# Gated cross-attention block with two routed mixture-of-experts feed-forward layers

A Trainium2 kernel in Tile, and a series of changes to it. Each change is traced through the code, then its result is given.

The kernel keeps 16 token tiles `xs` in SBUF, applies a first gated stage, and runs a first expert layer whose output rows go to `y_dram` and are fetched back by indirect DMA. Real attention for the last 64 tokens of each sequence, a second routing and a second expert layer follow. Work is written as Python generators, and `in_steps` interleaves them by the entries of `ORDER` and `FIRST_ORDER`, so these strings fix the traced order. In the part driven by `ORDER`, `manual_schedule` makes all five engines follow that order, while tracked dependences supply the waits between engines. Tiles of one tag share a few slots: the `ps` tags `g`, `u` and `o` have two each, and the fetched rows of tag `yk` have seven.

## The inputs

The reference program's inputs, by name, type and shape:

~~~text
x: float32 [4, 512, 512]
ctx_2048: float32 [4, 64, 512]
itok_Sx4_0_63: int32 [512, 4]
g_xattn: float32 [2]
g_ffn: float32 [2]
L0_xattn_desc_router: float32 [64, 512]
L0_xattn_W_q: float32 [512, 512]
L0_xattn_b_q: float32 [512]
L0_ffn_gate_w: float32 [32, 512]
L0_ffn_bias: float32 [32]
L0_ffn_w_gate: float32 [32, 256, 512]
L0_ffn_w_up: float32 [32, 256, 512]
L0_ffn_w_down: float32 [32, 512, 256]
L0_ffn_sg: float32 [256, 512]
L0_ffn_su: float32 [256, 512]
L0_ffn_sd: float32 [512, 256]
L1_ffn_router_w: float32 [8, 512]
L1_ffn_gate_w: float32 [8, 512, 352]
L1_ffn_up_w: float32 [8, 512, 352]
L1_ffn_down_w: float32 [8, 352, 512]
L1_ffn_s_gate_w: float32 [512, 704]
L1_ffn_s_gate_b: float32 [704]
L1_ffn_s_up_w: float32 [512, 704]
L1_ffn_s_up_b: float32 [704]
L1_ffn_s_down_w: float32 [704, 512]
L1_ffn_s_down_b: float32 [512]
~~~

## The kernel

This version passes the check below. Parts that the changes do not touch are left out, as marked.

~~~python
import math
from contextlib import ExitStack
import concourse.bass as bass
import concourse.tile as tile
from concourse import mybir
from concourse._compat import with_exitstack
from concourse.masks import make_identity
F32 = mybir.dt.float32
I32 = mybir.dt.int32
AF = mybir.ActivationFunctionType
ALU = mybir.AluOpType
AX = mybir.AxisListType
PSUM = bass.MemoryType.PSUM
DRAM = bass.MemoryType.DRAM
P = 128
B, S, D = 4, 512, 512
T = B * S
NT = T // P
TB = S // P
DC = D // P
N = 64
KSET = 4
HEADS = 16
HD = D // HEADS
# ... lines 25 to 27 left out
HC = CAP - P
NT2 = 3 * E0 // 2
YS = 2 * CAP + 1
NS = E0 // 2 * YS
E1, I1 = 8, 352
NT4 = (2 * T + E1 * (P - 1)) // P
NTS = 2 * T // P + E1 // 2
NCOL4 = E1 * T // P
ALL = 9
FETCH = [K0] * ALL + [5, 4, 3, 3, 3, 2, 2]
NROW = 9
ORDER = """
e3 s*9 e3*2 s*6 e3 k s*2 e3 s e3 s e3 k s e3 s*4 e2 s*2 q s*4 e2 n0 a0 a1 e2 s*5 n0*4 s*3 e2 t0*4 a0 l0 s*2 a0
e2*2 s*2 e2*2 a1 a0 s*4 n1 a1 l0 d0 n1*4 d0 s*2 l0 t1*4 d0 s*4 a0 d0 a0 a1 d0 l1 s*4 d0 l1 d0*2 a1 l1 a1 s*4 d0*2
d1 n3 n2 d1 n3*4 n2*4 d1 r0*2 d1 t3*4 l3 d1 r0 d1 l3*2 t2*4 l2 d1*2 r0*2 l2*2 d1*2 r0*4 r1 p r1 p d2 r1*3 d2 p*3
d2 r1*4 d2*3 w*2 p d2*4 d3 p d3 p*2 d3*8
"""
FIRST_ORDER = """
c0*4 c1*2 b0*2 f0 c1 f0*2 m0 c1 f1 j m0*2 b1 c2*2 f1 j f1 c2 m1*2 b1 m1 c2 j c2*4 n0 h0 t0 h0*3 f2 h0 t0*2 h0
f2 h0 t0 j t0*2 f2 m2 h0 m2 t0*2 m2*3 n1 h1 e0 h1*2 g0*2 h1*3 t1 r0 t1*2 h1*2 e0*2 t1 e0 t1*2 r0 e0 r0 t1*2
g1*2 e0 r0*2 r1*4 o e1 e0 j e1*2 e0 o*2 e1 j o e1 r1 o e1*3 o*2
"""
NYK = 7
AHEAD = [3, 7, 0, 4, 8, 6, 2, 5, 1]
NAHEAD = 22
LATE = """
3 3 7 7 11 11 15 0 0 0 4 4 4 8 3 7 11 15 8 8 8 12 12 12 5 5 5 5 1 1 1 1 9 9 9 9 9 13 13 13
6 6 6 2 2 2 10 10 10 14 2 6 10 14
"""
NW = 3
NW0 = 4
WROW = 2 * DC * I1
FROM = 43
IS = [2 * P + P // 2, 3 * P]
GROUPS = [[TB * b + g for b in range(B)] for g in range(TB)]
EARLY = 2
PLACE = {t: (g, j) for g, ts in enumerate(GROUPS) for j, t in enumerate(ts)}
EPS = 1e-5
BIG = 3.0e38
SENT = -3.3e38
HIT = 3.3e38
EXP = [1.000000032258689, 0.4999999419164143, 0.16666430800008777, 0.041668004726484326,
       0.008374195651311374, 0.0013843606757282282]
ATANH = [2.0000000079251326, 0.6666631453227477, 0.4002491838338203, 0.2796046659571802,
         0.28179035143824765]
@with_exitstack
def flamingo_gated(
    ctx: ExitStack,
    tc: tile.TileContext,
    x, xT, ctxs, kblk, vblk, itok, g_xattn, g_ffn,
    descT, w_q, b_q,
    gate0T, bias0, wgu0, wd0, wsgu0, wsd0,
    gate1T, wgu1, wd1, wsgu1a, wsgu1b, wsd1, sgb1, sub1, sdb1,
    out,
):
    nc = tc.nc
    V, A, G, PE = nc.vector, nc.scalar, nc.gpsimd, nc.tensor
    const = ctx.enter_context(tc.tile_pool(name="const", bufs=1))
    dram = ctx.enter_context(tc.tile_pool(name="dram", bufs=1, space=DRAM))
    sm = ctx.enter_context(tc.tile_pool(name="sm", bufs=2))
    work = ctx.enter_context(tc.tile_pool(name="work", bufs=2))
    ps_t = ctx.enter_context(tc.tile_pool(name="ps_t", bufs=2, space=PSUM))
    ps = ctx.enter_context(tc.tile_pool(name="ps", bufs=2, space=PSUM))
    h_dram = dram.tile([T, D + E0], F32, name="h_dram")
    y_dram = dram.tile([NS + P, D], F32, name="y_dram")
    cnt_dram = dram.tile([(NT + 1) * E0, P], F32, name="cnt_dram")
    h4_dram = dram.tile([T, D], F32, name="h4_dram")
    slot_dram = dram.tile([E1 * T, 2], F32, name="slot_dram")
    y4_dram = dram.tile([2 * T, D], F32, name="y4_dram")
    xs = [const.tile([P, D], F32, name=f"x{t}") for t in range(NT)]
    lnT = [const.tile([P, DC, S], F32, name=f"lnT{g}") for g in range(B)]
    descT_sb = const.tile([P, DC, N], F32, name="descT_sb")
    nc.sync.dma_start(out=descT_sb, in_=descT)
    wq_sb = []
    for ec in range(DC):
        wq = work.tile([P, D], F32, name=f"wq{ec}", tag="row", bufs=NROW)
        nc.sync.dma_start(out=wq, in_=w_q[ec * P : (ec + 1) * P, :])
        wq_sb.append(wq)
    itok_sb = const.tile([P, TB, KSET], I32, name="itok_sb")
    nc.sync.dma_start(out=itok_sb, in_=itok.rearrange("(s p) k -> p s k", p=P))
    bq_sb = const.tile([P, DC], F32, name="bq_sb")
    nc.sync.dma_start(out=bq_sb, in_=b_q)
    gx = const.tile([P, 2], F32, name="gx")
    nc.sync.dma_start(out=gx, in_=g_xattn.partition_broadcast(P))
    gf = const.tile([P, 2], F32, name="gf")
    nc.sync.dma_start(out=gf, in_=g_ffn.partition_broadcast(P))
    ctx_sb = const.tile([P, B // 2, D], F32, name="ctx_sb")
    gate0_sb = const.tile([P, DC, E0], F32, name="gate0_sb")
    bias0_sb = const.tile([P, E0], F32, name="bias0_sb")
    gate1_sb = const.tile([P, DC, E1], F32, name="gate1_sb")
# ... lines 118 to 131 left out
    ident = const.tile([P, P], F32, name="ident")
    make_identity(nc, ident)
    ones = const.tile([P, P], F32, name="ones")
    V.memset(ones, 1.0)
    tri = const.tile([P, P], F32, name="tri")
# ... lines 137 to 140 left out
    inv_n = const.tile([P, P], F32, name="inv_n")
    V.memset(inv_n, 1.0 / N)
    tokid = const.tile([P, NT], I32, name="tokid")
    G.iota(tokid, pattern=[[P, NT]], base=0, channel_multiplier=1)
    tok1 = const.tile([P, NT], F32, name="tok1")
    G.tensor_scalar(tok1, tokid, 1.0, None, ALU.add)
    scope12 = ExitStack()
    sm12 = scope12.enter_context(tc.tile_pool(name="sm12", bufs=1))
    tri1 = sm12.tile([P, P], F32, name="tri1")
    G.tensor_tensor(tri1, tri, ident, ALU.add)
    ident2 = sm12.tile([P, N], F32, name="ident2")
    G.tensor_tensor(ident2, ident[:, :N], ident[:, N:], ALU.add)
    iota_i = sm12.tile([P, N], I32, name="iota_i")
    G.iota(iota_i, pattern=[[1, N]], base=0, channel_multiplier=0)
    iota_f = sm12.tile([P, N], F32, name="iota_f")
    G.tensor_copy(iota_f, iota_i)
    NQ = NT2 // 3
    slot_no = const.tile([P, NQ, 3], F32, name="slot_no")
# ... lines 159 to 163 left out
    odd = const.tile([P, NQ, 3], F32, name="odd")
# ... lines 165 to 167 left out
    expert_i = sm12.tile([P, NQ, 3], I32, name="expert_i")
    G.iota(expert_i, pattern=[[2, NQ], [0, 3]], base=0, channel_multiplier=0)
    expert = const.tile([P, NQ, 3], F32, name="expert")
    G.tensor_copy(expert, expert_i)
    G.tensor_tensor(expert, expert, odd, ALU.add)
    neg4e = const.tile([P, NQ, 3], F32, name="neg4e")
    G.tensor_scalar(neg4e, expert, -float(P // E0), None, ALU.mult)
    zrow_i = sm12.tile([P, NQ, 2], I32, name="zrow_i")
    G.iota(zrow_i, pattern=[[-YS, NQ], [-2 * CAP, 2]], base=NS, channel_multiplier=1)
    zrow = sm12.tile([P, NQ, 2], F32, name="zrow")
    G.tensor_copy(zrow, zrow_i)
    way = sm12.tile([P, NQ, 2], F32, name="way")
    G.memset(way, -1.0)
    G.memset(way[:, :, 1], 1.0)
    wall = const.tile([P, NW, WROW + 3 * D], F32, name="wall")
# ... lines 183 to 186 left out
    def rsqrt_near(y, w, a):
        q = w[1]
        V.tensor_scalar(y.bitcast(I32), a.bitcast(I32), -0.5, 1597463007.0, ALU.mult, ALU.add)
        V.tensor_tensor(w[0], y, y, ALU.mult)
        V.tensor_tensor(w[0], w[0], a, ALU.mult)
        V.tensor_scalar(q, w[0], 0.375, -1.25, ALU.mult, ALU.add)
        V.tensor_tensor(q, q, w[0], ALU.mult)
        V.scalar_tensor_tensor(y, q, 1.875, y, ALU.add, ALU.mult)
    def rsqrt(a, n, tag):
        y = sm.tile([P, n], F32, name=f"rs_{tag}", tag=f"rs_{n}")
        w = sm.tile([P, 2, n], F32, name=f"rw_{tag}", tag=f"rw_{n}")
        rsqrt_near(y, (w[:, 0], w[:, 1]), a)
        w = w[:, 0]
        V.tensor_tensor(w, y, y, ALU.mult)
        V.scalar_tensor_tensor(w, w, -0.5, a, ALU.mult, ALU.mult)
        V.scalar_tensor_tensor(y, w, 1.5, y, ALU.add, ALU.mult)
        return y
# ... lines 204 to 215 left out
    def exp_neg(e, a, n, tag):
        m = sm.tile([P, n], F32, name=f"em_{tag}", tag=f"em_{tag}")
        q = sm.tile([P, n], F32, name=f"eq_{tag}", tag=f"eq_{tag}")
        exp_parts(e, a, m, q)
    def transposed(dst, src, name, part=slice(0, P)):
        pt = ps_t.tile([P, DC, P], F32, name=name, tag="pt")
        for c in range(DC):
            PE.transpose(pt[:, c, :], src[:, c * P : (c + 1) * P], ident)
        A.copy(dst, pt[:, :, part])
    def top_picks(s, k, width, v8, rep, mr):
        n = s.shape[1]
        for j in range(n):
            V.max(out=v8[:, j, :], in_=s[:, j, :width])
        V.tensor_copy(rep[:, :, :k], v8[:, :, :k])
        for j in range(n):
            V.match_replace(
                out=mr[:, j, :], in_to_replace=rep[:, j, :], in_values=s[:, j, :], imm_value=HIT
            )
    before = ExitStack()
    ENG = mybir.EngineType
    before.enter_context(tc.manual_schedule(engines={ENG.PE, ENG.DVE, ENG.Activation}))
    inv_sqrt_d = 1.0 / math.sqrt(D)
    NP = 2 * TB
    def tiles2(p):
        return [GROUPS[2 * p + a][k] for k in range(B) for a in range(2)]
    zero = work.tile([P, D], F32, name="zero", tag="row", bufs=NROW)
    G.memset(zero, 0.0)
    full = sm12.tile([E0, P], F32, name="full")
# ... lines 244 to 248 left out
    chain = sm12.tile([P, 7, NP * E0], F32, name="chain")
    flat = chain.rearrange("p a n -> p (a n)")
    itok_f = sm12.tile([P, TB, KSET], F32, name="itok_f")
    V.tensor_copy(itok_f, itok_sb)
    mask, bm = chain[:, 0, :].rearrange("p (g n) -> p g n", n=N), sm12.tile([P, TB, N], F32, name="bm")
# ... lines 254 to 263 left out
    pm = ps.tile([P, D], F32, name="pm", tag="g")
# ... lines 265 to 270 left out
    pb = ps.tile([1, N], F32, name="pb", tag="u")
# ... lines 272 to 275 left out
    msum = sm12.tile([P, 1], F32, name="msum")
    mrow = work.tile([P, D], F32, name="mrow", tag="sg")
# ... lines 278 to 280 left out
    bq_desc = sm12.tile([1, N], F32, name="bq_desc")
    V.tensor_copy(bq_desc, pb)
    pmt = ps.tile([P, DC + 1, N], F32, name="pmt", tag="u")
# ... lines 284 to 286 left out
    mT = sm12.tile([P, DC, N], F32, name="mT")
# ... lines 288 to 292 left out
    s1 = sm12.tile([P, NP, N + 6], F32, name="s1")
    G.memset(s1[:, :, N:], SENT)
    v1, rep1 = [sm12.tile([P, NP, 8], F32, name=n) for n in ("v1", "rep1")]
    G.memset(rep1, SENT)
    PARTS = [[0], [1], [2, 3]]
    stats1, scores1, wa1, gates1 = {}, {}, {}, {}
    def tiles1(u):
        return [t for g in PARTS[u] for t in GROUPS[g]]
    def look1(u):
        n = len(tiles1(u))
        s6 = sm12.tile([P, n, 6], F32, name=f"s61_{u}", tag=f"s61_{u}")
        mv = stats1[u] = sm12.tile([P, n, 2], F32, name=f"mv1_{u}", tag=f"mv1_{u}")
        for j, t in enumerate(tiles1(u)):
            V.bn_stats(s6[:, j, :], xs[t])
            V.bn_aggr(mv[:, j, :], s6[:, j, :])
            yield
    def score1(p):
        pss = ps.tile([P, S], F32, name=f"pss{p}", tag="g")
# ... lines 311 to 317 left out
        sT = work.tile([P, S], F32, name=f"sT{p}", tag="sg")
        A.copy(sT, pss)
        scores1[p] = ps_t.tile([P, B, 2 * N], F32, name=f"pst{p}", tag="pt")
# ... lines 321 to 323 left out
    def pick1(u):
        na = len(PARTS[u])
        n = B * na
        a = sm12.tile([P, 3, n], F32, name=f"a1_{u}", tag="a1", bufs=2)
# ... lines 328 to 350 left out
        wa = wa1[u] = sm12.tile([P, n, N], F32, name=f"wa{u}", tag=f"wa{n}")
# ... lines 352 to 356 left out
    norms2 = [sm12.tile([P, 5, NP], F32, name=f"n2_{p}") for p in range(2)]
    def mix1(u):
# ... lines 359 to 361 left out
        pw = ps_t.tile([P, na, 2, P], F32, name=f"pw{u}", tag="pt")
# ... lines 363 to 366 left out
        wT = work.tile([P, 2, 2, P], F32, name=f"wT{u}", tag="xnT", bufs=3)
        A.copy(wT[:, :na], pw)
        yield
        def sums(kk, a):
            for r in range(2):
# ... lines 372 to 374 left out
                po = ps.tile([P, D], F32, name=f"po1_{t}", tag="ou"[(kk * na + a) % 2])
# ... lines 376 to 380 left out
        def means(c):
            V.tensor_scalar(a5[:, 0, c], a5[:, 4, c], -1.0 / D, None, ALU.mult)
        def squares(i):
            t = tiles2(p)[i]
            sq = work.tile([P, S], F32, name=f"sq{t}", tag="sg")
            A.activation(sq, xs[t], AF.Square, bias=a5[:, 0, i : i + 1], accum_out=a5[:, 1, i : i + 1])
# ... lines 387 to 395 left out
    def cols(t):
        g, j = PLACE[t]
        return lnT[g][:, :, j * P : (j + 1) * P]
    def norm2(p):
        nm, ss, va, nb, _ = [norms2[p][:, j, :] for j in range(5)]
        V.tensor_scalar(va, ss, 1.0 / D, EPS, ALU.mult, ALU.add)
        rs = rsqrt(va, NP, f"b{p}")
        V.tensor_tensor(nb, nm, rs, ALU.mult)
        norms2[p] = rs, nb
        yield
    hs = {}
    def rows2_(p):
        rs, nb = norms2[p]
        for j, t in enumerate(tiles2(p)):
            h = hs[t] = work.tile([P, D], F32, name=f"h{t}", tag="row", bufs=NROW)
            if p == 0:
                A.activation(h, xs[t], AF.Identity, bias=nb[:, j : j + 1], scale=rs[:, j : j + 1])
            else:
                V.tensor_scalar(h, xs[t], rs[:, j : j + 1], nb[:, j : j + 1], ALU.mult, ALU.add)
            nc.sync.dma_start(out=h_dram[t * P : (t + 1) * P, :D], in_=h)
            yield
    def turn2(p):
        for t in tiles2(p):
            transposed(cols(t), hs.pop(t), f"pth{t}")
            yield
    lgs = {}
    def logits2(p):
        pl = ps.tile([P, S], F32, name=f"pl{p}", tag="u")
# ... lines 424 to 430 left out
        lT = work.tile([P, S], F32, name=f"lT{p}", tag="sg")
        A.copy(lT[: 2 * E0, :], pl[: 2 * E0, :])
        plt = ps_t.tile([P, B, 2 * E0], F32, name=f"plt{p}", tag="pt")
        for k in range(B):
            PE.transpose(plt[:, k, :], lT[: 2 * E0, k * P : (k + 1) * P], ident[: 2 * E0, : 2 * E0])
        lgs[p] = sm12.tile([P, NP * E0], F32, name=f"lg{p}", tag="lg", bufs=2)
        A.copy(lgs[p], plt.rearrange("p k e -> p (k e)"))
        yield
    s2 = sm12.tile([P, NP, E0 + 2], F32, name="s2")
    G.memset(s2[:, :, E0:], SENT)
    v2, rep2 = [sm12.tile([P, NP, 8], F32, name=n) for n in ("v2", "rep2")]
    G.memset(rep2, SENT)
    sel2 = sm12.tile([P, B, TB, E0], F32, name="sel2")
    rows2 = sm12.tile([P, B, TB, E0], F32, name="rows2")
    G.memset(rows2[:, :, 0, :], 0.0)
    def gate2(p):
# ... lines 447 to 482 left out
        r = sm12.tile([P, NP], F32, name=f"r2_{p}", tag="r2")
# ... lines 484 to 486 left out
        wts = sm12.tile([P, B, 2, E0], F32, name=f"wts{p}", tag="wts")
# ... lines 488 to 494 left out
    def load_w0(w, wgu_d, wd_d):
        wgu = wbuf0[w % NW0][:, : 2 * DC * I0].rearrange("p (c i) -> p c i", c=DC)
        wd = wbuf0[w % NW0][:, 2 * DC * I0 :].rearrange("p (c d) -> p c d", d=D)
        nc.sync.dma_start(out=wgu, in_=wgu_d)
        nc.sync.dma_start(out=wd, in_=wd_d)
        return wgu, wd
    lim = const.tile([P, 2], F32, name="lim")
# ... lines 502 to 505 left out
    def shared0(g, wgu, wd, early):
        it = work.tile([P, I0 // P, S], F32, name=f"it0s_{g}", tag="it")
        for ic in range(I0 // P):
            pg = ps.tile([P, S], F32, name=f"pg0s_{g}_{ic}", tag="g")
            pu = ps.tile([P, S], F32, name=f"pu0s_{g}_{ic}", tag="u")
# ... lines 511 to 517 left out
            sg = work.tile([P, 512], F32, name=f"sg0s_{g}_{ic}", tag="sg")
            A.activation(sg, pg, AF.Silu)
            if early:
                A.mul(it[:, ic, :], pu, gf[:, 0:1])
                G.tensor_tensor(it[:, ic, :], it[:, ic, :], sg, ALU.mult)
                G.tensor_scalar(it[:, ic, :], it[:, ic, :], lim[:, 0:1], lim[:, 1:2], ALU.min, ALU.max)
            else:
                V.scalar_tensor_tensor(it[:, ic, :], sg, gf[:, 0:1], pu, ALU.mult, ALU.mult)
                V.tensor_scalar(it[:, ic, :], it[:, ic, :], lim[:, 0:1], lim[:, 1:2], ALU.min, ALU.max)
            yield
        for j, t in enumerate(GROUPS[g]):
            po = ps.tile([P, D], F32, name=f"po0s_{t}", tag="o")
            if early:
                PE.matmul(po, lhsT=ident, rhs=xs[t], start=True, stop=False)
            for ic in range(I0 // P):
                PE.matmul(
                    po, lhsT=it[:, ic, j * P : (j + 1) * P], rhs=wd[:, ic, :],
                    start=(ic == 0 and not early), stop=(ic == I0 // P - 1),
                )
            if early:
                A.copy(xs[t], po)
            else:
                V.tensor_tensor(xs[t], po, xs[t], ALU.add)
            yield
    def run(steps):
        for _ in steps:
            pass
    def filler():
        while True:
            pj = ps_t.tile([P, DC, P], F32, name="pj", tag="pt")
            PE.matmul(pj.rearrange("p c t -> p (c t)"), lhsT=ones, rhs=ctx_sb[:, 0, :], start=True, stop=True)
            yield
    def in_steps(order, does):
        does = does | {"j": filler()}
        for what in order.split():
            what, _, n = what.partition("*")
            for _ in range(int(n or 1)):
                next(does[what])
        for what, steps in does.items():
            assert what == "j" or next(steps, steps) is steps, what
    upto = sm12.tile([P, B + 1, E0], F32, name="upto")
    G.memset(upto[:, 0, :], 0.0)
    row_sum = sm12.tile([P, B, E0], F32, name="row_sum")
    look2 = const.tile([P, NT2], I32, name="look2")
    tok2 = const.tile([P, NT2], F32, name="tok2")
    slots2 = slot_no.rearrange("p q r -> p (q r)")
    get2 = const.tile([P, NT2], I32, name="get2")
    rows_of = const.tile([P, NT, 8], I32, name="rows_of")
# ... lines 566 to 569 left out
    def count2():
# ... lines 571 to 575 left out
        ptot = ps.tile([P, NT, E0], F32, name="ptot", tag="g")
# ... lines 577 to 579 left out
        pcnt = ps.tile([P, B, P], F32, name="pcnt", tag="u")
# ... lines 581 to 583 left out
        counts = work.tile([P, B, P], F32, name="counts", tag="row", bufs=NROW)
# ... lines 585 to 587 left out
        ppos = ps.tile([P, NT, E0], F32, name="ppos", tag="o")
# ... lines 589 to 592 left out
        in_tile = sm12.tile([P, 2, E0], F32, name="in_tile")
# ... lines 594 to 602 left out
        lookf = sm12.tile([P, NQ, 3], F32, name="lookf")
# ... lines 604 to 618 left out
        V.tensor_tensor(key2, key2, zrow_, ALU.add)
        V.scalar_tensor_tensor(kept2[:, ALL:], ppos[:, ALL:], float(CAP), sel[:, ALL:], ALU.is_lt, ALU.mult)
        V.tensor_tensor(key2[:, :ALL], key2[:, :ALL], sel[:, :ALL], ALU.mult)
        V.tensor_tensor(key2[:, ALL:], key2[:, ALL:], kept2[:, ALL:], ALU.mult)
        yield
    ws0 = load_w0(0, wsgu0, wsd0)
# ... lines 625 to 636 left out
    def views4(w):
        wgu = wbuf[w % NW][:, :WROW].rearrange("p (a c i) -> p a c i", a=2, c=DC)
        return wgu, wbuf[w % NW][:, WROW:].rearrange("p (c d) -> p c d", d=D)
    chunks = [(0, P), (P, P), (2 * P, I1 - 2 * P)]
    def views_s4(u, w):
        gu, d = wbuf[w % NW][:, : 2 * DC * IS[u]], wbuf[w % NW][:, 2 * DC * IS[u] :]
        return gu.rearrange("p (a c i) -> p a c i", a=2, c=DC), d[:, : (3 - u) * D].rearrange("p (c d) -> p c d", d=D)
    def load_shared4(u, w, queue=nc.sync):
        wgu, wd = views_s4(u, w)
        queue.dma_start(out=wgu, in_=(wsgu1a, wsgu1b)[u])
        queue.dma_start(out=wd[:, 0:2, :], in_=wsd1[u * IS[0] :, :][: 2 * P, :].rearrange("(c p) d -> p c d", p=P))
        if u == 0:
            for h in range(2):
                queue.dma_start(out=wd[h * N : (h + 1) * N, 2, :], in_=wsd1[2 * P : IS[0], :])
    W4 = 3 + E0
    W5 = W4 + 1 + NTS
    weights, rows0, share, its = {}, {}, {}, {}
    def parts0(i):
        q, r = divmod(i, 3)
        if r == 1:
            return [(slice(0, HC), 2 * q), (slice(HC, P), 2 * q + 1)]
        return [(slice(0, P), 2 * q + r // 2)]
    def weights0(e):
        weights[e] = load_w0(1 + e, wgu0[e], wd0[e])
    FIND = [range(0, 2), range(2, 4)] + [range(i, i + 4) for i in range(4, NT2, 4)]
    found = {}
    def find0(k):
        found[k] = work.tile([P, 4, P], F32, name=f"found{k}", tag="xn")
        for j, i in enumerate(FIND[k]):
            G.indirect_dma_start(
                out=found[k][:, j, :],
                out_offset=None,
                in_=cnt_dram[:, :],
                in_offset=bass.IndirectOffsetOnAxis(ap=look2[:, i : i + 1], axis=0),
                bounds_check=(NT + 1) * E0 - 1,
                oob_is_err=False,
            )
            yield
    def count0(k):
        c, n, f = slice(FIND[k][0], FIND[k][-1] + 1), len(FIND[k]), found.pop(k)
        V.tensor_tensor(f[:, :n], f[:, :n], slots2[:, c, None].to_broadcast([P, n, P]), ALU.is_le)
        tok = tok2[:, c]
        ct = sm.tile([P, 4], F32, name=f"ct{k}", tag="ct")
        V.tensor_reduce(ct[:, :n], f[:, :n], AX.X, ALU.add)
        V.tensor_tensor(tok, tok, ct[:, :n], ALU.add)
        V.tensor_scalar(get2[:, c], tok, float(T - 1), None, ALU.min)
    def get0(i):
        rows0[i] = work.tile([P, D + E0], F32, name=f"xb{i}", tag="row", bufs=NROW)
        G.indirect_dma_start(
            out=rows0[i],
            out_offset=None,
            in_=h_dram[:, :],
            in_offset=bass.IndirectOffsetOnAxis(ap=get2[:, i : i + 1], axis=0),
            bounds_check=T - 1,
            oob_is_err=False,
        )
    xbTs = [lnT[q][:, :, : 3 * P] for q in range(2)]
    H0 = P + HC
    def in0(i):
        q, r = divmod(i, 3)
        xb = rows0.pop(i)
        transposed(xbTs[q % 2][:, :, r * P : (r + 1) * P], xb, f"ptb{i}")
        share[i] = sm.tile([P, 1], F32, name=f"share{i}", tag="share", bufs=8)
        for p_, e in parts0(i):
            V.tensor_copy(share[i][p_, :], xb[p_, D + e : D + e + 1])
    def up0(e):
        q, s_ = divmod(e, 2)
        x_ = xbTs[q % 2][:, :, s_ * H0 : (s_ + 1) * H0]
        two = [ps.tile([P, 2, H0], F32, name=f"{n}{e}", tag=n) for n in "gu"]
        for a, p_ in enumerate(two):
            for ic in range(2):
                for c in range(DC):
                    PE.matmul(
                        p_[:, ic, :], lhsT=weights[e][0][:, c, a * I0 + ic * P : a * I0 + (ic + 1) * P],
                        rhs=x_[:, c, :], start=(c == 0), stop=(c == DC - 1),
                    )
        sg = work.tile([P, 2, H0], F32, name=f"sgb{e}", tag="sg")
        A.activation(sg, two[0], AF.Silu)
        its[e] = work.tile([P, 2, H0], F32, name=f"itb{e}", tag="it")
        V.tensor_tensor(its[e], two[1], sg, ALU.mult)
    def down0(i):
        po = ps.tile([P, D], F32, name=f"pob{i}", tag="o")
# ... lines 719 to 726 left out
        y = work.tile([P, D], F32, name=f"y{i}", tag="row", bufs=NROW)
        V.tensor_scalar(y, po, share.pop(i), None, ALU.mult)
        return y
    def mean3(b):
        pmn = ps.tile([P, D], F32, name=f"pmn{b}", tag="o")
        h = slice(b % 2 * N, (b % 2 + 1) * N)
        PE.matmul(pmn, lhsT=inv_n[h, :], rhs=ctx_sb[h, b // 2, :], start=True, stop=True)
        for t in range(b * TB, (b + 1) * TB):
            n = N if t % TB == TB - 1 else P
            V.scalar_tensor_tensor(xs[t][:n, :], pmn[:n, :], gx[:n, 1:2], xs[t][:n, :], ALU.mult, ALU.add)
    for e in range(NW0 - 1):
        weights0(e)
# ... lines 739 to 747 left out
    k2 = sm12.tile([P, NT, 8], F32, name="k2")
# ... lines 749 to 752 left out
    over = sm12.tile([P, len(some)], F32, name="over")
    for j, t in enumerate(some):
        V.tensor_scalar(over[:, j : j + 1], k2[:, t, FETCH[t] : FETCH[t] + 1], 0.0, None, ALU.is_gt)
    beyond = const.tile([P, 1], I32, name="beyond")
# ... lines 757 to 761 left out
    find = find0(3)
    next(find)
    next(find)
    def late(i, n):
        if i >= FROM:
            for _ in range(n):
                if len(coming) == NYK - 1:
                    add4()
                ask4(i)
    def after0(i):
        nonlocal find, ws0
        q, r = divmod(i, 3)
        k = (i + 6) // 4 + 1
        if i % 4 == 2 and k < len(FIND):
            count0(k)
            find = find0(k + 1) if k + 1 < len(FIND) else iter(())
        if i + 6 < NT2:
            get0(i + 6)
        next(find, None)
        y = down0(i)
        e = 2 * q + NW0 - 1 + r
        if r and e < E0:
            weights0(e)
        elif r and e == E0:
            ws0 = load_w0(1 + E0, wsgu0, wsd0)
        for n in range(0, P, HC if r == 1 else P):
            at = q * YS + r * P + (n > 0 or r == 2) + n
            m = HC if r == 1 else P
            nc.sync.dma_start(out=y_dram[at : at + m, :], in_=y[n : n + m, :])
        late(i, NYK - 1 if i == FROM else 3)
        if i in (5, 11):
            mean3(2 + i // 6)
        if i == 17:
            pov = ps.tile([P, len(some)], F32, name="pov", tag="o")
            PE.matmul(pov, lhsT=ones, rhs=over, start=True, stop=True)
            n_over = sm12.tile([P, 1], F32, name="n_over")
            V.tensor_reduce(n_over, pov, AX.X, ALU.add)
            V.tensor_copy(beyond, n_over)
# ... lines 800 to 804 left out
    coming = []
    def pair0(q):
        i = 3 * q
        if q:
            after0(i - 1)
        up0(2 * q + 1)
        late(i - 1, 2)
        if i + 3 < NT2:
            in0(i + 3)
            in0(i + 4)
        after0(i)
        after0(i + 1)
        if i + 3 < NT2:
            up0(2 * q + 2)
            late(i + 1, 2)
            in0(i + 5)
    for q in range(FROM // 3):
        pair0(q)
    scope12.close()
    c4 = ctx.enter_context(tc.tile_pool(name="c4", bufs=1))
    sm4 = ctx.enter_context(tc.tile_pool(name="sm4", bufs=2))
    scope3 = ExitStack()
    between = scope3.enter_context(tc.tile_pool(name="between", bufs=1))
    TURN = [0, 1, 3, 2]
    T2 = 2 * TB
    s4, mr4 = [[c4.tile([P, T2, E1 + 6], F32, name=f"{n}_{i}") for i in range(2)] for n in ("s4", "mr4")]
    v84, rep4 = [[c4.tile([P, T2, 8], F32, name=f"{n}_{i}") for i in range(2)] for n in ("v84", "rep4")]
    sel4 = [c4.tile([P, T2, E1], F32, name=f"sel4_{i}") for i in range(2)]
# ... lines 833 to 835 left out
    prior4 = c4.tile([P, NT + 1, E1], F32, name="prior4")
    G.memset(prior4[:, 0, :], 0.0)
    base_i = c4.tile([P, E1], I32, name="base_i")
    G.iota(base_i, pattern=[[-T, E1]], base=E1 * T, channel_multiplier=0)
    base4 = c4.tile([P, E1], F32, name="base4")
    G.tensor_copy(base4, base_i)
    ent = c4.tile([P, NT, 2, 2], F32, name="ent")
    ent_i = c4.tile([P, NT, 2], I32, name="ent_i")
    for i in range(2):
        for k in range(2):
            g, g2 = TURN[2 * i : 2 * i + 2]
            G.iota(
                ent_i[:, i * T2 : (i + 1) * T2, k].rearrange("p (g j) -> p g j", g=2),
# ... lines 849 to 851 left out
    cmask = c4.tile([P, N], F32, name="cmask")
# ... lines 853 to 857 left out
    gate1p = c4.tile([P, DC, 32], F32, name="gate1p")
    G.memset(gate1p, 0.0)
    G.tensor_copy(gate1p[:, :, :E1], gate1_sb)
    fold = c4.tile([P, E1], F32, name="fold")
# ... lines 862 to 864 left out
    tile_i = c4.tile([P, NT4], I32, name="tile_i")
# ... lines 866 to 870 left out
    stats4 = [c4.tile([P, 3, TB], F32, name=f"st4_{g}") for g in range(B)]
    def look4(t):
        g, j = PLACE[t]
        V.tensor_scalar(stats4[g][:, 1, j : j + 1], stats4[g][:, 0, j : j + 1], -1.0 / D, None, ALU.mult)
        sq = work.tile([P, D], F32, name=f"sq4_{t}", tag="xn")
        A.activation(
            sq, xs[t], AF.Square, bias=stats4[g][:, 1, j : j + 1], accum_out=stats4[g][:, 2, j : j + 1]
        )
    def fetch(t, k, pool, tag, bufs, rows=NS + P):
        yk = pool.tile([P, D], F32, name=f"yk{t}_{k}", tag=tag, bufs=bufs)
        G.indirect_dma_start(
            out=yk,
            out_offset=None,
            in_=y_dram[:rows, :],
            in_offset=bass.IndirectOffsetOnAxis(ap=rows_of[:, t, k : k + 1], axis=0),
            bounds_check=rows - 1,
            oob_is_err=False,
        )
        return yk
    def open_after(i):
        q, r = divmod(i, 3)
        return 2 * (NQ - 1 - q) + (2, 1, 0)[r]
    ready = [min(i for i in range(NT2) if open_after(i) < K0 - k) for k in range(K0)]
    todo = [(t, k) for k in range(K0) for t in AHEAD][:NAHEAD]
    for t in map(int, LATE.split()):
        todo.append((t, sum(t == t_ for t_, _ in todo)))
    assert sorted(todo) == [(t, k) for t in range(NT) for k in range(FETCH[t])]
    def ask4(i):
        if todo:
            t, k = todo.pop(0)
            rows = NS + P
            if i < NT2 - 1:
                assert t < ALL and ready[k] <= i
                q, r = divmod(ready[k], 3)
                rows = q * YS + (P, 2 * P + 1, YS)[r]
            coming.append((t, k, fetch(t, k, between, "yk", NYK, rows)))
    def add4():
        t, k, yk = coming.pop(0)
        g, j = PLACE[t]
        if k < FETCH[t] - 1:
            V.tensor_tensor(xs[t], xs[t], yk, ALU.add)
        else:
            V.scalar_tensor_tensor(
                xs[t], xs[t], 1.0, yk, ALU.mult, ALU.add, accum_out=stats4[g][:, 0, j : j + 1]
            )
            look4(t)
    def sums4():
        while coming:
            add4()
            ask4(NT2 - 1)
            yield
    def scales4(g, tag):
        a = sm4.tile([P, 2, TB], F32, name=f"va4_{tag}", tag="va4", bufs=3)
        V.tensor_scalar(a[:, 0, :], stats4[g][:, 2, :], 1.0 / D, EPS, ALU.mult, ALU.add)
        rs = rsqrt(a[:, 0, :], TB, f"ln4_{tag}")
        V.tensor_tensor(a[:, 1, :], stats4[g][:, 1, :], rs, ALU.mult)
        return rs, a[:, 1, :]
    rows4n = {}
    def norm4(g):
        rs, nb = scales4(g, f"d{g}")
        for j, t in enumerate(GROUPS[g]):
            yield
            rows4n[t] = work.tile([P, D], F32, name=f"xn4_{t}", tag="row", bufs=NROW)
            A.activation(rows4n[t], xs[t], AF.Identity, bias=nb[:, j : j + 1], scale=rs[:, j : j + 1])
            nc.sync.dma_start(out=h4_dram[t * P : (t + 1) * P, :], in_=rows4n[t])
        yield
    def turn_in4(g):
        for t in GROUPS[g]:
            transposed(cols(t), rows4n.pop(t), f"pt4_{t}")
            yield
    def logits4(g):
        pl = ps.tile([P, S], F32, name=f"pl4_{g}", tag="u")
        for c in range(DC):
            PE.matmul(pl[32 * c : 32 * c + 32, :], lhsT=gate1p[:, c, :], rhs=lnT[g][:, c, :], start=True, stop=True)
        lT = work.tile([P, S], F32, name=f"lT4_{g}", tag="xn")
        A.copy(lT, pl)
        yield
        pl = ps_t.tile([P, TB, E1], F32, name=f"plt4_{g}", tag="pt")
        for j in range(TB):
            PE.matmul(pl[:, j, :], lhsT=lT[:, j * P : (j + 1) * P], rhs=fold, start=True, stop=True)
        def take():
            i, h = divmod(TURN.index(g), 2)
            h = slice(h * TB, (h + 1) * TB)
            s, v8, rep, mr, sel = [v[i][:, h] for v in (s4, v84, rep4, mr4, sel4)]
            V.tensor_copy(s[:, :, :E1], pl)
            for j in range(TB):
                V.max(out=v8[:, j, :], in_=s[:, j, :E1])
            V.tensor_copy(rep[:, :, :2], v8[:, :, :2])
            for j in range(TB):
                V.match_replace(out=mr[:, j, :], in_to_replace=rep[:, j, :], in_values=s[:, j, :], imm_value=HIT)
            V.tensor_scalar(sel, mr[:, :, :E1], HIT, None, ALU.is_equal)
            n = TURN.index(g) * TB
            for j in range(TB):
                V.tensor_tensor(prior4[:, n + j + 1, :], prior4[:, n + j, :], sel[:, j, :], ALU.add)
        yield take
    def places4(i):
        pos = ps.tile([P, T2, E1], F32, name=f"pos4_{i}", tag="u")
        PE.matmul(pos, lhsT=tri, rhs=sel4[i], start=True, stop=False)
        PE.matmul(pos, lhsT=ones, rhs=prior4[:, i * T2 : (i + 1) * T2, :], start=False, stop=True)
        return pos
    def route4(i):
# ... lines 972 to 974 left out
        key = sm4.tile([P, T2, E1], F32, name=f"key4_{i}", tag="key4", bufs=1)
# ... lines 976 to 979 left out
        k8 = sm4.tile([P, T2, 8], F32, name=f"k84_{i}", tag="k84", bufs=1)
        for j in range(T2):
            V.max(out=k8[:, j, :], in_=key[:, j, :])
        slot = sm4.tile([P, T2, 2], I32, name=f"slot4_{i}", tag="slot4")
        V.tensor_scalar(slot, k8[:, :, 0:2], -1.0, float(E1 * T), ALU.mult, ALU.add)
        yield
        p = sm4.tile([P, T2, E1], F32, name=f"p4_{i}", tag="p4", bufs=1)
        a = sm4.tile([P, T2, E1], F32, name=f"a4_{i}", tag="a4", bufs=1)
# ... lines 988 to 991 left out
        r = sm4.tile([P, T2], F32, name=f"r4_{i}", tag="r4")
# ... lines 993 to 1002 left out
        for n in range(T2):
            for k in range(2):
                d = G.indirect_dma_start(
                    out=slot_dram[:, :],
                    out_offset=bass.IndirectOffsetOnAxis(ap=slot[:, n, k : k + 1], axis=0),
                    in_=ent[:, i * T2 + n, k, :],
                    in_offset=None,
                    bounds_check=E1 * T - 1,
                    oob_is_err=False,
                )
                tc.declare_no_dep(d.ins, group="slot4", reason="slots are distinct")
                tc.add_to_no_dep_group("slot4", d.ins)
            if n % 2:
                yield
    gb_sb = c4.tile([P, 2, 3], F32, name="gb_sb")
    ub_sb = c4.tile([P, 2, 3], F32, name="ub_sb")
    nc.sync.dma_start(out=gb_sb, in_=sgb1)
    nc.sync.dma_start(out=ub_sb, in_=sub1)
    def keys3(b, queue=nc.sync):
        if b < 2:
            kb = between.tile([P, DC, 4, N], F32, name=f"kb{b}", tag="kb", bufs=2)
            vb = between.tile([P, HEADS // 2, 2, HD], F32, name=f"vb{b}", tag="vb", bufs=2)
        else:
            w = wbuf0[0][:, b % 2 * W0 // 2 :][:, : W0 // 2]
            kb = w[:, : DC * 4 * N].rearrange("p (c h n) -> p c h n", h=4, n=N)
            vb = w[:, DC * 4 * N :].rearrange("p (g h d) -> p g h d", h=2, d=HD)
        queue.dma_start(out=kb, in_=kblk[b])
        queue.dma_start(out=vb, in_=vblk[b])
        return kb, vb
    spare = [lnT[3], wbuf0[2][:, : DC * S].rearrange("p (c s) -> p c s", s=S)]
    pairs3 = [(2 * pair, 2 * pair + 1) for pair in range(2)]
    kv3 = {b: keys3(b) for b in pairs3[0]}
    for q in range(FROM // 3, NQ):
        pair0(q)
    after0(NT2 - 1)
    loop.close()
    by_hand.close()
    with tc.If(nc.values_load(beyond[0:1, :], min_val=0, max_val=P * NT) > 0):
        for t in some:
            for k in range(FETCH[t], K0):
                V.tensor_tensor(xs[t], xs[t], fetch(t, k, work, "row", NROW), ALU.add)
    by_hand.enter_context(tc.manual_schedule(engines={ENG.PE, ENG.DVE}))
    cneg = c4.tile([P, N], F32, name="cneg")
# ... lines 1046 to 1048 left out
    def query3():
        rs, nb = scales4(B - 1, "q")
        for j, t in enumerate(GROUPS[B - 1]):
            q = work.tile([P, D], F32, name=f"q{t}", tag="row", bufs=NROW)
            A.activation(q, xs[t], AF.Identity, bias=nb[:, j : j + 1], scale=rs[:, j : j + 1])
            queries.append(q)
    def stage3(pair):
        bs = pairs3[pair]
        last = GROUPS[B - 1][2 * pair : 2 * pair + 2]
        qs = queries[2 * pair : 2 * pair + 2]
        qT2 = work.tile([P, 2, DC, N], F32, name=f"qT{pair}", tag="xnT", bufs=3)
        qTs = [qT2[:, j] for j in range(2)]
        for qT, q, t in zip(qTs, qs, last):
            transposed(qT, q, f"ptq{t}", part=slice(P - N, P))
        yield
        at_, aT_ = [spare[pair][:, c : c + 2, :] for c in (0, 2)]
        at = at_.rearrange("p c (h k) -> p (c h) k", k=N)
        aT = aT_.rearrange("p c (r m) -> p (c r) m", m=P)
        pqs = []
        kbs, vbs = zip(*[kv3[b] for b in bs])
        for half in range(2):
            pq = ps.tile([P, 8, N], F32, name=f"pq{pair}_{half}", tag="gu"[half])
            for j, b in enumerate(bs):
                for cc in range(2):
                    c = 2 * half + cc
# ... lines 1074 to 1085 left out
        mx = sm.tile([P, HEADS], F32, name=f"mx{pair}", tag="mx")
# ... lines 1087 to 1094 left out
        for half in range(2):
            pt = ps_t.tile([P, 4, P], F32, name=f"pta{pair}_{half}", tag="pt")
# ... lines 1097 to 1101 left out
        for j, b in enumerate(bs):
            pa = ps.tile([P, D], F32, name=f"pa{b}", tag="o")
# ... lines 1104 to 1118 left out
    def shared4(u, w, g, wd2=None):
        wgu, wd = views_s4(u, w)
        it = work.tile([P, 3, S], F32, name=f"it1_{u}_{g}", tag="it")
        for ic in range(3):
            pg = ps.tile([P, S], F32, name=f"pg1_{u}_{g}_{ic}", tag="g")
            pu = ps.tile([P, S], F32, name=f"pu1_{u}_{g}_{ic}", tag="u")
# ... lines 1125 to 1136 left out
            sg = work.tile([P, S], F32, name=f"sg1_{u}_{g}_{ic}", tag="sg")
# ... lines 1138 to 1142 left out
        for j in range(TB // 2):
            two = (j, j + TB // 2)
            pos = [ps.tile([P, D], F32, name=f"po1_{u}_{g}_{k}", tag="o") for k in two]
# ... lines 1146 to 1162 left out
    def gather(out_, src, idx, n):
        G.indirect_dma_start(
            out=out_,
            out_offset=None,
            in_=src[:, :],
            in_offset=bass.IndirectOffsetOnAxis(ap=idx, axis=0),
            bounds_check=n - 1,
            oob_is_err=False,
        )
    at4 = [W4 + 1 + i if i < NTS else W5 + 1 + (i - NTS) % 2 for i in range(NT4)]
    wrow, gat4, put4 = [c4.tile([P, NT4], I32, name=n) for n in ("wrow", "gat4", "put4")]
    used = c4.tile([P, 1], I32, name="used")
    slots = c4.tile([P, 2, NT4], F32, name="slots")
    def weights4(i):
        wgu, wd = views4(at4[i])
        gather(wgu.rearrange("p a c i -> p (a c i)"), wgu1, wrow[:, i : i + 1], E1 * P)
        gather(wd.rearrange("p c d -> p (c d)"), wd1, wrow[:, i : i + 1], E1 * P)
    def plan4():
        total4 = ps.tile([P, E1], F32, name="total4", tag="o")
        PE.matmul(total4, lhsT=ones, rhs=prior4[:, NT, :], start=True, stop=True)
        yield
        plan = c4.tile([P, 2, E1], F32, name="plan")
# ... lines 1185 to 1192 left out
        eid, same, tile_f, tile_c = [c4.tile([P, NT4], F32, name=n) for n in ("eid", "same", "tile_f", "tile_c")]
        V.tensor_copy(tile_f, tile_i)
        V.tensor_copy(tile_c, tile_i)
        part_f = c4.tile([P, 1], F32, name="part_f")
# ... lines 1197 to 1201 left out
        used_f = c4.tile([P, 1], F32, name="used_f")
# ... lines 1203 to 1210 left out
        column, more = tile_f, c4.tile([P, NT4], F32, name="more")
# ... lines 1212 to 1214 left out
        pick4 = c4.tile([P, NT4], F32, name="pick4")
        V.tensor_scalar(pick4, column, part_f, None, ALU.is_equal)
        yield
        tab4 = c4.tile([P, P, 2], F32, name="tab4")
        G.dma_start(out=tab4, in_=slot_dram.rearrange("(c p) k -> c p k", p=P))
        yield
        pslot = ps.tile([P, 2, NT4], F32, name="pslot", tag="u")
# ... lines 1222 to 1232 left out
        yield
    queue = ExitStack()
    queue.enter_context(tc.manual_schedule(engines={ENG.Pool, ENG.Activation, ENG.SP}))
    def logs(g):
        lg = logits4(g)
        next(lg)
        yield
        take = next(lg)
        yield
        take()
        yield
    def loads():
        load_shared4(0, W4, A)
        yield
        kv3.update({b: keys3(b, A) for b in pairs3[1]})
        yield
    def first_weights():
        for i in range(NW - 1):
            weights4(i)
            yield
    def query():
        query3()
        yield
    does = {"s": sums4(), "p": plan4(), "k": loads(), "w": first_weights(), "q": query()}
    for g in range(B):
        does |= {f"d{g}": shared4(0, W4, g), f"n{g}": norm4(g), f"t{g}": turn_in4(g), f"l{g}": logs(g)}
    for i in range(2):
        does |= {f"a{i}": stage3(i), f"r{i}": route4(i), f"e{i + 2}": shared0(i + 2, *ws0, False)}
    in_steps(ORDER, does)
    queue.close()
    scope3.close()
    d4 = ctx.enter_context(tc.tile_pool(name="d4", bufs=1))
    wd2 = d4.tile([P, D], F32, name="wd2")
    nc.sync.dma_start(out=wd2, in_=wsd1[IS[0] + 2 * P :, :])
    half_db = d4.tile([P, D], F32, name="half_db")
    nc.sync.dma_start(out=half_db, in_=sdb1.partition_broadcast(P))
# ... lines 1269 to 1271 left out
    def rows4(i):
        xrs[i] = work.tile([P, D], F32, name=f"xr{i}", tag="row", bufs=NROW)
        gather(xrs[i], h4_dram, gat4[:, i : i + 1], T)
    def in4(i):
        xrTs[i] = work.tile([P, DC, P], F32, name=f"xrT{i}", tag="xnT", bufs=3)
        x32 = work.tile([P, DC, B4, 32], F32, name=f"x32_{i}", tag="row", bufs=NROW)
        A.copy(x32, xrs.pop(i).rearrange("p (r c d) -> p c r d", r=B4, c=DC))
        transposed(xrTs[i], x32.rearrange("p c r d -> p (c r d)"), f"ptr{i}")
    def pair_rows4(i):
        rp = d4.tile([P, 2, D], F32, name=f"rp{i}", tag="rp", bufs=3)
        for j in range(2):
            gather(rp[:, j, :], h4_dram, gat4[:, i + j : i + j + 1], T)
        q = d4.tile([P, 2, B4, P], F32, name=f"q{i}", tag="q", bufs=2)
# ... lines 1285 to 1291 left out
    def in4_blocks(i):
        xrTs[i] = work.tile([P, DC, P], F32, name=f"xrT{i}", tag="xnT", bufs=3)
        V.transpose(
            out=xrTs[i].rearrange("p c (a t) -> p a c t", a=B4),
            in_=xqs.pop(i).rearrange("p a (c t) -> p a c t", t=32),
        )
    def up4(i):
        (wgu, _), xbT = views4(at4[i]), xrTs.pop(i)
        pg = ps.tile([P, I1], F32, name=f"pgr{i}", tag="g")
        pu = ps.tile([P, I1], F32, name=f"pur{i}", tag="u")
# ... lines 1302 to 1304 left out
        sg = work.tile([P, 512], F32, name=f"sgr{i}", tag="sg")
# ... lines 1306 to 1308 left out
    def turn4(i, tag="it"):
        pt = ps_t.tile([P, 3, P], F32, name=f"pti{i}", tag="pt")
        it = work.tile([P, 3, P], F32, name=f"itr{i}", tag=tag)
        sg = sgs.pop(i)
        for ic, (i0, ni) in enumerate(chunks):
            PE.transpose(pt[:ni, ic, :], sg[:, i0 : i0 + ni], ident)
        A.copy(it[:, 0:2, :], pt[:, 0:2, :])
        A.copy(it[: I1 - 2 * P, 2, :], pt[: I1 - 2 * P, 2, :])
        its[i] = it
    def down4(i):
        (_, wd), it = views4(at4[i]), its.pop(i)
        po = ps.tile([P, D], F32, name=f"por{i}", tag="o")
        for ic, (i0, ni) in enumerate(chunks):
            PE.matmul(po, lhsT=it[:ni, ic, :], rhs=wd[:ni, ic, :], start=(ic == 0), stop=(ic == 2))
        yr = work.tile([P, D], F32, name=f"yr{i}", tag="row", bufs=NROW)
# ... lines 1324 to 1335 left out
    BYPE = 4
# ... lines 1337 to 1376 left out
    for t in [t for ts in GROUPS for t in ts]:
        for k in range(2):
            yr = work.tile([P, D], F32, name=f"y4_{t}_{k}", tag="row", bufs=NROW)
# ... lines 1380 to 1385 left out
    def k_major(w):
        w = np.asarray(w)
        *lead, k, m = w.shape
        w = w.reshape(*lead, k // P, P, m)
        return np.ascontiguousarray(np.moveaxis(w, -3, -2))
    def by_32(w):
        w = np.asarray(w)
        *lead, k, m = w.shape
        w = w.reshape(*lead, P // 32, k // P, 32, m)
        return np.ascontiguousarray(np.moveaxis(w, -3, -2).reshape(*lead, P, k // P, m))
    def t(w):
        return np.swapaxes(np.asarray(w), -1, -2)
    def beside(g, u):
        return np.concatenate([t(g), t(u)], axis=-1)
    def by_chunk(v):
        v = np.asarray(v)
        v = np.concatenate([v[: IS[0]], v[IS[0] - P // 2 :]])
        return np.ascontiguousarray(v.reshape(2, 3, P).transpose(2, 0, 1))
    def shared1(part):
        return np.stack([k_major(np.asarray(i[f"L1_ffn_s_{n}_w"])[:, part]) for n in ("gate", "up")], axis=1)
# ... lines 1406 to 1447 left out
def kernel(**inputs):
# ... lines 1449 to 1452 left out
    for name, a in _host_layout(inputs).items():
        arrays[f"in_{name}_dram"] = a
        args.append(
            nc.dram_tensor(f"in_{name}_dram", a.shape, mybir.dt.from_np(a.dtype), kind="ExternalInput").ap()
        )
    args.append(nc.dram_tensor("out_0_dram", (T, D), F32, kind="ExternalOutput").ap())
# ... lines 1459 to 1463 left out
~~~

## The check

Each version is built for the chip and then run in the instruction-level simulator with its race detector on. The run must end, and the outputs must be finite and agree with the reference within bounds. A version can fail by a data race (a PSUM bank conflict among them), a semaphore race, a deadlock, NaN or inf, wrong values, a read of memory that it has not written, or a refusal by the build. The simulator fills memory that was never written with NaN and refuses most reads of bytes that still belong to an earlier tile. Tile gives a tile its slot at its first write; tiles of one tag take their slots in the order in which the code first writes them, while other ready work may be reordered; a deadlock over slots is found when the kernel is built.

## Change 1, to the kernel above

This one passes the check and is taken as given; a later change starts from it.

~~~diff
--- before.py
+++ after.py
@@ -37,9 +37,9 @@
 FETCH = [K0] * ALL + [5, 4, 3, 3, 3, 2, 2]
 NROW = 9
 ORDER = """
-e3 s*9 e3*2 s*6 e3 k s*2 e3 s e3 s e3 k s e3 s*4 e2 s*2 q s*4 e2 n0 a0 a1 e2 s*5 n0*4 s*3 e2 t0*4 a0 l0 s*2 a0
-e2*2 s*2 e2*2 a1 a0 s*4 n1 a1 l0 d0 n1*4 d0 s*2 l0 t1*4 d0 s*4 a0 d0 a0 a1 d0 l1 s*4 d0 l1 d0*2 a1 l1 a1 s*4 d0*2
-d1 n3 n2 d1 n3*4 n2*4 d1 r0*2 d1 t3*4 l3 d1 r0 d1 l3*2 t2*4 l2 d1*2 r0*2 l2*2 d1*2 r0*4 r1 p r1 p d2 r1*3 d2 p*3
+e3 k*3 s*9 e3*2 s*7 e3 s*2 e3 s e3 s e3 s e3 s e2 s q s*3 e2 n0 a0 a1 e2 s*6 n0*4 s*3 e2 t0*4 a0 l0 s*3 a0
+e2*2 s*2 e2*2 a1 a0 n1 s*2 a1 l0 d0 n1*4 d0 s*2 l0 a0 t1*4 l1 d0 s*4 a0 a1 s*4 n2 d0 l1 a1 d0 l1 d0 a1 n2*4 d0*2
+n3 d0*2 t2*4 l2 n3*4 d1 r0*2 d1 l2*2 t3*4 l3 d1 r0 l3*2 d1*2 r1 p r0*2 d1 r1 p d1*2 r0*4 r1 d1*2 r1*2 d2 p d2 p*2
 d2 r1*4 d2*3 w*2 p d2*4 d3 p d3 p*2 d3*8
 """
 FIRST_ORDER = """
@@ -49,15 +49,12 @@
 """
 NYK = 7
 AHEAD = [3, 7, 0, 4, 8, 6, 2, 5, 1]
-NAHEAD = 22
-LATE = """
-3 3 7 7 11 11 15 0 0 0 4 4 4 8 3 7 11 15 8 8 8 12 12 12 5 5 5 5 1 1 1 1 9 9 9 9 9 13 13 13
-6 6 6 2 2 2 10 10 10 14 2 6 10 14
-"""
+NAHEAD = 30
+LATE = "3 7 11 11 15 0 0 4 4 4 8 8 3 7 11 15 8 12 12 12 5 5 5 1 1 1 9 9 9 9 9 13 13 13 6 6 2 2 10 10 10 14 2 6 10 14"
 NW = 3
 NW0 = 4
 WROW = 2 * DC * I1
-FROM = 43
+FROM = 41
 IS = [2 * P + P // 2, 3 * P]
 GROUPS = [[TB * b + g for b in range(B)] for g in range(TB)]
 EARLY = 2
@@ -641,13 +638,13 @@
     def views_s4(u, w):
         gu, d = wbuf[w % NW][:, : 2 * DC * IS[u]], wbuf[w % NW][:, 2 * DC * IS[u] :]
         return gu.rearrange("p (a c i) -> p a c i", a=2, c=DC), d[:, : (3 - u) * D].rearrange("p (c d) -> p c d", d=D)
-    def load_shared4(u, w, queue=nc.sync):
+    def load_shared4(u, w):
         wgu, wd = views_s4(u, w)
-        queue.dma_start(out=wgu, in_=(wsgu1a, wsgu1b)[u])
-        queue.dma_start(out=wd[:, 0:2, :], in_=wsd1[u * IS[0] :, :][: 2 * P, :].rearrange("(c p) d -> p c d", p=P))
+        nc.sync.dma_start(out=wgu, in_=(wsgu1a, wsgu1b)[u])
+        nc.sync.dma_start(out=wd[:, 0:2, :], in_=wsd1[u * IS[0] :, :][: 2 * P, :].rearrange("(c p) d -> p c d", p=P))
         if u == 0:
             for h in range(2):
-                queue.dma_start(out=wd[h * N : (h + 1) * N, 2, :], in_=wsd1[2 * P : IS[0], :])
+                nc.sync.dma_start(out=wd[h * N : (h + 1) * N, 2, :], in_=wsd1[2 * P : IS[0], :])
     W4 = 3 + E0
     W5 = W4 + 1 + NTS
     weights, rows0, share, its = {}, {}, {}, {}
@@ -825,7 +822,7 @@
     sm4 = ctx.enter_context(tc.tile_pool(name="sm4", bufs=2))
     scope3 = ExitStack()
     between = scope3.enter_context(tc.tile_pool(name="between", bufs=1))
-    TURN = [0, 1, 3, 2]
+    TURN = [0, 1, 2, 3]
     T2 = 2 * TB
     s4, mr4 = [[c4.tile([P, T2, E1 + 6], F32, name=f"{n}_{i}") for i in range(2)] for n in ("s4", "mr4")]
     v84, rep4 = [[c4.tile([P, T2, 8], F32, name=f"{n}_{i}") for i in range(2)] for n in ("v84", "rep4")]
@@ -1018,7 +1015,7 @@
     ub_sb = c4.tile([P, 2, 3], F32, name="ub_sb")
     nc.sync.dma_start(out=gb_sb, in_=sgb1)
     nc.sync.dma_start(out=ub_sb, in_=sub1)
-    def keys3(b, queue=nc.sync):
+    def keys3(b):
         if b < 2:
             kb = between.tile([P, DC, 4, N], F32, name=f"kb{b}", tag="kb", bufs=2)
             vb = between.tile([P, HEADS // 2, 2, HD], F32, name=f"vb{b}", tag="vb", bufs=2)
@@ -1026,12 +1023,12 @@
             w = wbuf0[0][:, b % 2 * W0 // 2 :][:, : W0 // 2]
             kb = w[:, : DC * 4 * N].rearrange("p (c h n) -> p c h n", h=4, n=N)
             vb = w[:, DC * 4 * N :].rearrange("p (g h d) -> p g h d", h=2, d=HD)
-        queue.dma_start(out=kb, in_=kblk[b])
-        queue.dma_start(out=vb, in_=vblk[b])
+        nc.sync.dma_start(out=kb, in_=kblk[b])
+        nc.sync.dma_start(out=vb, in_=vblk[b])
         return kb, vb
     spare = [lnT[3], wbuf0[2][:, : DC * S].rearrange("p (c s) -> p c s", s=S)]
     pairs3 = [(2 * pair, 2 * pair + 1) for pair in range(2)]
-    kv3 = {b: keys3(b) for b in pairs3[0]}
+    kv3 = {}
     for q in range(FROM // 3, NQ):
         pair0(q)
     after0(NT2 - 1)
@@ -1242,10 +1239,11 @@
         take()
         yield
     def loads():
-        load_shared4(0, W4, A)
-        yield
-        kv3.update({b: keys3(b, A) for b in pairs3[1]})
-        yield
+        load_shared4(0, W4)
+        yield
+        for bs in pairs3:
+            kv3.update({b: keys3(b) for b in bs})
+            yield
     def first_weights():
         for i in range(NW - 1):
             weights4(i)
~~~

## Change 2, on top of change 1

This one passes the check and is taken as given; some later changes start from it.

~~~diff
--- before.py
+++ after.py
@@ -551,7 +551,7 @@
             for _ in range(int(n or 1)):
                 next(does[what])
         for what, steps in does.items():
-            assert what == "j" or next(steps, steps) is steps, what
+            assert what == "j" or next(steps, None) is None
     upto = sm12.tile([P, B + 1, E0], F32, name="upto")
     G.memset(upto[:, 0, :], 0.0)
     row_sum = sm12.tile([P, B, E0], F32, name="row_sum")
@@ -759,6 +759,7 @@
     find = find0(3)
     next(find)
     next(find)
+    stored = []
     def late(i, n):
         if i >= FROM:
             for _ in range(n):
@@ -799,7 +800,7 @@
     up0(0)
     in0(2)
     weights0(NW0 - 1)
-    coming = []
+    asked, coming = [], []
     def pair0(q):
         i = 3 * q
         if q:
@@ -873,17 +874,17 @@
         A.activation(
             sq, xs[t], AF.Square, bias=stats4[g][:, 1, j : j + 1], accum_out=stats4[g][:, 2, j : j + 1]
         )
-    def fetch(t, k, pool, tag, bufs, rows=NS + P):
+    def fetch(t, k, pool, tag, bufs):
         yk = pool.tile([P, D], F32, name=f"yk{t}_{k}", tag=tag, bufs=bufs)
-        G.indirect_dma_start(
+        d = G.indirect_dma_start(
             out=yk,
             out_offset=None,
-            in_=y_dram[:rows, :],
+            in_=y_dram[:, :],
             in_offset=bass.IndirectOffsetOnAxis(ap=rows_of[:, t, k : k + 1], axis=0),
-            bounds_check=rows - 1,
+            bounds_check=NS + P - 1,
             oob_is_err=False,
         )
-        return yk
+        return yk, d.ins
     def open_after(i):
         q, r = divmod(i, 3)
         return 2 * (NQ - 1 - q) + (2, 1, 0)[r]
@@ -895,12 +896,14 @@
     def ask4(i):
         if todo:
             t, k = todo.pop(0)
-            rows = NS + P
-            if i < NT2 - 1:
-                assert t < ALL and ready[k] <= i
-                q, r = divmod(ready[k], 3)
-                rows = q * YS + (P, 2 * P + 1, YS)[r]
-            coming.append((t, k, fetch(t, k, between, "yk", NYK, rows)))
+            last = ready[k] if t < ALL else NT2 - 1
+            assert i >= last
+            yk, f = fetch(t, k, between, "yk", NYK)
+            for j, d in stored:
+                if j > last:
+                    tc.declare_no_dep(f, d, reason="the rows fetched lie below")
+            asked.append((f, last))
+            coming.append((t, k, yk))
     def add4():
         t, k, yk = coming.pop(0)
         g, j = PLACE[t]
@@ -1037,7 +1040,7 @@
     with tc.If(nc.values_load(beyond[0:1, :], min_val=0, max_val=P * NT) > 0):
         for t in some:
             for k in range(FETCH[t], K0):
-                V.tensor_tensor(xs[t], xs[t], fetch(t, k, work, "row", NROW), ALU.add)
+                V.tensor_tensor(xs[t], xs[t], fetch(t, k, work, "row", NROW)[0], ALU.add)
     by_hand.enter_context(tc.manual_schedule(engines={ENG.PE, ENG.DVE}))
     cneg = c4.tile([P, N], F32, name="cneg")
     V.tensor_scalar(cneg, cmask, 1.0, 10000.0, ALU.subtract, ALU.mult)
~~~

## Change 3, on top of change 2

~~~diff
--- before.py
+++ after.py
@@ -785,8 +785,12 @@
         for n in range(0, P, HC if r == 1 else P):
             at = q * YS + r * P + (n > 0 or r == 2) + n
             m = HC if r == 1 else P
-            nc.sync.dma_start(out=y_dram[at : at + m, :], in_=y[n : n + m, :])
-        late(i, NYK - 1 if i == FROM else 3)
+            d = nc.sync.dma_start(out=y_dram[at : at + m, :], in_=y[n : n + m, :])
+            stored.append((i, d.ins))
+            for f, last in asked:
+                if i > last:
+                    tc.declare_no_dep(d.ins, f, reason="the rows fetched lie below")
+        late(i, 3)
         if i in (5, 11):
             mean3(2 + i // 6)
         if i == 17:
~~~

The change records each `y_dram` store, declares it independent of earlier fetches whose `last` is smaller, and makes `late` ask for three rows at `FROM` too. Two things are to be checked: whether the `s` entries of `ORDER` still add every fetched row and complete `stats4` before `query3` and `norm4`, and whether a fetch never reads rows of a store declared independent of it.

With `NT2 = 48`, the calls of `late` from `i = 41` on now ask 3+2+3+3+2+3+2+3+3+3 = 27 rows. Six stay in `coming`, so 21 are added there. Of the 76 rows in `todo`, 55 adds are left to `sums4`, and `ORDER` has 52 `s`. Before `q` stand 23, which makes 44 adds. In `todo` the last rows of tiles 3, 7, 11 and 15 are numbers 43, 44, 45 and 46.

At `q`, then, `look4(11)` and `look4(15)` have not been traced. `query3` calls `scales4(B - 1, "q")`, which reads `stats4[g][:, 2, :]` over all four columns, and columns 2 and 3 of `stats4[3]` have no writer yet. The pool `c4` was opened after `scope12.close()`, so those bytes still belong to an earlier tile, and the read is refused. The values would be garbage on a chip too.

The declared pairs do not decide: each joins a store `i` only to a fetch with `last` below `i`. The end test stops nothing, since an unfinished generator also yields `None`.

Verdict: it reads memory that it has not written, or goes out of bounds.

Result: the version read memory that it had not written, or went out of bounds.

~~~text
RuntimeError: Attempt to read data for sbuf tensor st4_3_2823 (id: 389) accessed memory that's potentially conflicting with
  - chain_206 (line 246, id: 60)
~~~

## Change 4, on top of change 2

~~~diff
--- before.py
+++ after.py
@@ -39,7 +39,7 @@
 ORDER = """
 e3 k*3 s*9 e3*2 s*7 e3 s*2 e3 s e3 s e3 s e3 s e2 s q s*3 e2 n0 a0 a1 e2 s*6 n0*4 s*3 e2 t0*4 a0 l0 s*3 a0
 e2*2 s*2 e2*2 a1 a0 n1 s*2 a1 l0 d0 n1*4 d0 s*2 l0 a0 t1*4 l1 d0 s*4 a0 a1 s*4 n2 d0 l1 a1 d0 l1 d0 a1 n2*4 d0*2
-n3 d0*2 t2*4 l2 n3*4 d1 r0*2 d1 l2*2 t3*4 l3 d1 r0 l3*2 d1*2 r1 p r0*2 d1 r1 p d1*2 r0*4 r1 d1*2 r1*2 d2 p d2 p*2
+n3 d0*2 t2*4 l2 n3*4 d1 r0*2 d1 l2*2 t3*4 l3 d1 r0 l3*2 d1*2 r1 p r0*2 d1 r1 d1*2 p r0*4 r1 d1*2 r1*2 d2 p d2 p*2
 d2 r1*4 d2*3 w*2 p d2*4 d3 p d3 p*2 d3*8
 """
 FIRST_ORDER = """
@@ -785,8 +785,12 @@
         for n in range(0, P, HC if r == 1 else P):
             at = q * YS + r * P + (n > 0 or r == 2) + n
             m = HC if r == 1 else P
-            nc.sync.dma_start(out=y_dram[at : at + m, :], in_=y[n : n + m, :])
-        late(i, NYK - 1 if i == FROM else 3)
+            d = nc.sync.dma_start(out=y_dram[at : at + m, :], in_=y[n : n + m, :])
+            stored.append((i, d.ins))
+            for f, last in asked:
+                if i > last:
+                    tc.declare_no_dep(d.ins, f, reason="the rows fetched lie below")
+        late(i, 3)
         if i in (5, 11):
             mean3(2 + i // 6)
         if i == 17:
~~~

The change moves one `p` in `ORDER` behind `d1*2`, records `y_dram` stores with declared non-dependences, and makes `late` ask for three rows at `FROM` too. Two things are to be checked: whether `total4` is read before the `po1` tiles of `shared4` need its slot of tag `o`, and whether the `s` entries still complete `stats4` before `query3` and `norm4` and drain `coming`.

`plan4` writes `total4`, tag `o` of `ps` with two slots, and yields; no read stands before that `yield`, so the read belongs to the second `p` or a later one. `ORDER` gives `shared4` ten `d1` steps for three `ic` passes and two `j` passes, which fits two steps a pass. Five precede the first `p`, and `r0*2 d1 r1 d1*2` now puts three more before the second. Steps seven and eight, the pass `j = 0` with `two = (0, 2)`, therefore run while `total4` holds one slot. The `po1` tile for 0 takes the other, and the tile for 2 finds none.

`manual_schedule` holds PE and DVE to traced order. The matmul into the tile for 2 waits for `total4` to be released; the lines that read `total4` and that drain the pair are left out, but with both on VectorE the read stands behind the drain, and the drain waits for the matmul. That closes the circle.

A second fault lies in `late(i, 3)`: 21 adds plus 23 `s` give 44 before `q`, while group 3 ends with row 46, and 55 steps are needed against 52. It shows only when the kernel runs; the slot circle stops the build first.

Verdict: it deadlocks.

Result: the version deadlocked.

~~~text
DeadlockException: Deadlock detected!
Tile po1_0_1_2_4391 (needed by I-4394, InstMatmult from kernel.py::1153) is waiting for a slot of tag 'o' of pool 'ps' (bufs=2); all of that tag's slots are held by po1_0_1_0_4390, total4_4359.
If the tiles on a line above must be live at the same time, raise bufs= for their tag or give some of them another tag.
  line 1464, in kernel: with tile.TileContext(nc) as tc:
~~~

## Change 5, to the kernel above

~~~diff
--- before.py
+++ after.py
@@ -38,7 +38,7 @@
 NROW = 9
 ORDER = """
 e3 s*9 e3*2 s*6 e3 k s*2 e3 s e3 s e3 k s e3 s*4 e2 s*2 q s*4 e2 n0 a0 a1 e2 s*5 n0*4 s*3 e2 t0*4 a0 l0 s*2 a0
-e2*2 s*2 e2*2 a1 a0 s*4 n1 a1 l0 d0 n1*4 d0 s*2 l0 t1*4 d0 s*4 a0 d0 a0 a1 d0 l1 s*4 d0 l1 d0*2 a1 l1 a1 s*4 d0*2
+e2*2 s*2 e2*2 a1 a0 s*4 n1 a1 l0 d0 n1*4 d0 s*2 l0 t1*4 d0 s*4 a0 d0 a0 a1 d0 l1 s*4 d0 l1 d0*2 a1 l1 s*4 a1 d0*2
 d1 n3 n2 d1 n3*4 n2*4 d1 r0*2 d1 t3*4 l3 d1 r0 d1 l3*2 t2*4 l2 d1*2 r0*2 l2*2 d1*2 r0*4 r1 p r1 p d2 r1*3 d2 p*3
 d2 r1*4 d2*3 w*2 p d2*4 d3 p d3 p*2 d3*8
 """
~~~

The change moves the last `a1` step in `ORDER` from before to after a run of four `s` steps. Two things are to be checked: whether the last step of `stage3(1)` still completes its updates before `norm4(3)` reads `xs` and `stats4[3]`, and whether the new order of `stage3`, `add4`, `look4` and `shared4` leaves no wait cycle over the slots of tags `o`, `xn` and `yk`.

Six `a1` entries drive `stage3(1)`, whose `last` is `GROUPS[B - 1][2:4]`, tiles 11 and 15. The moved entry is the sixth; behind it stand `d0*2` and then `d1 n3`, where `norm4(3)` first calls `scales4`. The four `s` entries now ahead of it are the last of 60, rows 73 to 76 of `todo`: tiles 2, 6, 10 and 14. Their `add4` and `look4` touch those tiles and `stats4[2]`, nothing of group 3. The order before `norm4(3)` holds.

Tag `o` has two slots, and the two `pa` tiles can fill both. Between the fifth and sixth `a1` stand the third `l1`, which only runs `take()`, and the four `s`; neither asks for an `o` tile. The next request is in `d0*2`, behind the sixth `a1`. In tag `xn`, the `lT` of group 1 was read in the second `l1`, and each `sq` has no reader. `todo` is empty after 70 adds, so rows 73 to 76 were already asked, into `yk` slots that earlier adds had freed. None of the four `s` waits for the sixth `a1`, so no circle forms.

Verdict: it passes the check.

Result: the version passed the check.
